# A change to a kernel

A Trainium2 kernel in raw Bass. Each change is traced through the code before it is run; then its result is given, and at the end why.

## The inputs

From the reference program:

~~~python
kernel_name = 'mk_seq_postln_d1_jaxref_r8_49c361'
_drawn_inputs = setup_inputs
def setup_inputs(seed: int=0):
    np.random.seed(seed)
    _w = jnp.asarray
    def _L0_attn_setup():
        import jax, jax.numpy as jnp
        import numpy as np
        N_HEAD = 16
        N_EMBED = 256
        N_BLOCK = 256
        THETA = 10000.0
        def _rope_cos_sin(n_head, head_dim):
            freqs = THETA ** (-(jnp.arange(0, head_dim, 2, dtype=jnp.float32) / head_dim))
            t = jnp.arange(n_head, dtype=jnp.float32)
            ang = jnp.outer(t, freqs)
            return (jnp.cos(ang)[None, :, None, :], jnp.sin(ang)[None, :, None, :])
        def _apply_rope(x, cos, sin):
            B, H, T, hd = x.shape
            xp = x.reshape(B, H, T, hd // 2, 2)
            a, b = (xp[..., 0], xp[..., 1])
            out = jnp.stack([a * cos - b * sin, a * sin + b * cos], axis=-1)
            return out.reshape(B, H, T, hd)
        key = jax.random.key(seed)
        ks = jax.random.split(key, 5)
        E = N_EMBED
        x = jax.random.normal(ks[0], (2, 256, E), dtype=jnp.float32)
        s = 1.0 / np.sqrt(E)
        w_attn = jax.random.normal(ks[1], (E, 3 * E), dtype=jnp.float32) * s
        b_attn = jnp.zeros((3 * E,), dtype=jnp.float32)
        w_proj = jax.random.normal(ks[2], (E, E), dtype=jnp.float32) * s
        b_proj = jnp.zeros((E,), dtype=jnp.float32)
        return {'x': x, 'w_attn': w_attn, 'b_attn': b_attn, 'w_proj': w_proj, 'b_proj': b_proj}
    _L0_attn_in = _L0_attn_setup()
    def _L0_ffn_setup():
        import jax, jax.numpy as jnp
        import numpy as np
        D_MODEL = 256
        FFN = 512
        N_EXPERTS = 8
        TOP_K = 2
        key = jax.random.key(seed)
        k1, k2, k3, k4 = jax.random.split(key, 4)
        scale = 0.02
        hidden_states = jax.random.normal(k1, (4, 128, D_MODEL), dtype=jnp.float32)
        router_w = jax.random.normal(k2, (N_EXPERTS, D_MODEL), dtype=jnp.float32) * scale
        ws = jax.random.normal(k3, (N_EXPERTS, 2 * FFN, D_MODEL), dtype=jnp.float32) * scale
        w2s = jax.random.normal(k4, (N_EXPERTS, D_MODEL, FFN), dtype=jnp.float32) * scale
        return {'hidden_states': hidden_states, 'router_w': router_w, 'ws': ws, 'w2s': w2s}
    _L0_ffn_in = _L0_ffn_setup()
    _d = {'L0_attn_x': _L0_attn_in['x'], 'L0_attn_w_attn': _L0_attn_in['w_attn'], 'L0_attn_b_attn': _L0_attn_in['b_attn'], 'L0_attn_w_proj': _L0_attn_in['w_proj'], 'L0_attn_b_proj': _L0_attn_in['b_proj'], 'L0_ffn_router_w': _L0_ffn_in['router_w'], 'L0_ffn_ws': _L0_ffn_in['ws'], 'L0_ffn_w2s': _L0_ffn_in['w2s']}
    _x0 = _d['L0_attn_x']
    _d['L0_attn_x'] = jax.random.normal(jax.random.fold_in(jax.random.key(seed), 1), (4, 512, 256), dtype=_x0.dtype)
    del _x0
    return _d
def setup_inputs(seed=0):
    import zlib
    import numpy as np
    out = dict(_drawn_inputs(seed))
    spreads = {'L0_attn_b_attn': (0.0, 0.751), 'L0_attn_b_proj': (0.0, 0.1)}
    factors = {'L0_ffn_router_w': 3.812, 'L0_ffn_ws': 3.319, 'L0_ffn_w2s': 3.322}
    for name, (base, spread) in spreads.items():
        noise = np.random.default_rng([zlib.crc32(name.encode()), seed]).standard_normal(out[name].shape)
        drawn = base * np.exp(spread * noise) if base else spread * noise
        out[name] = jnp.asarray(drawn.astype(out[name].dtype))
    for name, factor in factors.items():
        out[name] = (out[name] * factor).astype(out[name].dtype)
    return out
~~~

## The kernel

This version passes the check below. Parts that the changes do not touch are left out, as marked.

~~~python
import concourse.bass as bass
from concourse import mybir
from contextlib import ExitStack
import numpy as np
F32 = mybir.dt.float32
BF16 = mybir.dt.bfloat16
F16 = mybir.dt.float16
I32 = mybir.dt.int32
U32 = mybir.dt.uint32
ALU = mybir.AluOpType
ACT = mybir.ActivationFunctionType
AX = mybir.AxisListType
P = 128
B, T, E = 4, 512, 256
H, HD = 16, 16
NTOK = B * T
NTT = NTOK // P
TT = T // P
KC = E // P
NG = 4
GH = H // NG
# ... lines 22 to 28 left out
MPARTS = 2
SKM = SK + MPARTS * GH
NX, FF, TOPK = 8, 512, 2
REGION = NTOK
NTILES = NTOK * TOPK // P + NX - 1
TRIO = 3
NTAB = P
NLIST = NTILES + TRIO
NEARLY = ((B - 1) * T * TOPK - NX * (P - 1) + P - 1) // P
NLATE = NTILES - NEARLY
NSLOT = P
NCOL = NX * (REGION // P) + NTILES
ROW = E + TOPK
EPS = 1e-5
LOW = -3e38
XSCALE = 2.0 ** 11
WSCALE = 2.0 ** 15
# ... lines 46 to 51 stand in the diff
        self.n = 0
    def step(self):
        self.n += 1
        return self.n
def block_kernel(nc, x, xT, w_attn, b_attn, w_proj, b_proj, router_wT, w1T, w2T, cos_sin, cf, cb, kones, tokid, unused, out):
    ctx = ExitStack()
    with ctx:
        def sb(name, shape, dt=F32):
            return ctx.enter_context(nc.sbuf_tensor(name, shape, dt))
        def sem(name):
            return ctx.enter_context(nc.semaphore(name))
# ... lines 63 to 66 left out
        acc_dram = dram("sum_rows", (NTOK + P, E), F32)
        W1 = sb("W1", [P, SPARE + NUNIT * UNIT])
        w1h = W1[:, :].bitcast(F16)
# ... lines 70 to 76 left out
        WP = sb("WP", [P, 2, E])
        RW = sb("RW", [P, KC, NX])
        BP = sb("BP", [P, E])
        VR = sb("VR", [P, NTT, E])
        X1 = sb("X1", [P, TT, E])
        X1S = sb("X1S", [P, TT, ROW])
        X1P = X1S[:, :, 0:E].bitcast(F16)
        X1W = X1S[:, :, E:ROW]
        IDH = sb("IDH", [P, P], F16)
# ... lines 86 to 91 stand in the diff
        SW = sb("SW", [P, 1])
        CW = sb("CW", [P, 1])
        TOK = sb("TOK", [P, NTT], I32)
        TAB = sb("TAB", [1, 2, NLIST], I32)
        DUMP = sb("DUMP", [P, 2], I32)
        KQ = [sb(f"KQ{g}", [P, 2, GH, T], BF16) for g in range(NG)]
        K, Q = ([KQ[g][:, n, :, :] for g in range(NG)] for n in range(2))
        W2 = [KQ[g][:, :, :, :].rearrange("p a h t -> p (a h t)").bitcast(F32) for g in range(2)]
        W2 += [sb(f"W2{g}", [P, NX * E])[:, :] for g in range(2, 4)]
        VA = [sb(f"VA{p}", [P, TT, GH, 2 * HD]) for p in range(2)]
        O = sb("O", [P, T])
        PT = [sb(f"PT{n}", [P, 2 * T]) for n in range(NTG)]
        RC = sb("RC", [P, TT, GH, 1])
        AO = sb("AO", [P, TT, E])
        MX = [sb(f"MX{p}", [P, GH, TT]) for p in range(2)]
        NM = sb("NM", [P, 2, TT, GH])
        NP = [sb(f"NP{p}", [P, TT, MPARTS * GH], BF16) for p in range(2)]
        XB = sb("XB", [P, TT, E])
# ... lines 110 to 113 left out
        MHALF = sb("MHALF", [P, 1])
# ... lines 115 to 149 left out
        BC = sb("BC", [P, 4])
        ONE = sb("ONE", [P, 1])
        EX0 = sb("EX0", [P, 1])
        XGR = [Q[3].rearrange("p h t -> p (h t)").bitcast(F32)[:, ROW * n:ROW * n + ROW] for n in range(3)]
        XG = [rows[:, 0:E].bitcast(F16) for rows in XGR]
        XGW = [rows[:, E:ROW] for rows in XGR]
        XGT = [PT[1][:, 256 * n:256 * n + 256].bitcast(F16).rearrange("p (r k t) -> p r k t", r=2, k=KC) for n in range(3)]
# ... lines 157 to 162 stand in the diff
        WS = sb("WS", [P, NTILES])
        NF = sb("NF", [P, NX])
        GE = sb("GE", [P, NX, 16])
        NT = sb("NT", [P, NX])
        CT = sb("CT", [P, NX])
        FT = sb("FT", [P, NX])
        TAKEN = sb("TAKEN", [P, NX])
# ... lines 170 to 176 left out
        PS = ctx.enter_context(nc.psum_tensor("PS", [P, 8, 512], F32))
        bank = [PS[:, n, :] for n in range(8)]
        Sb = [bank[0], bank[1]]
        STb = [PS[:, 2 + 2 * n:4 + 2 * n, :] for n in range(2)]
        Ob = bank[6]
        MISC = bank[7]
        Ot = MISC.rearrange("p (i h d) -> p i h d", i=TT, h=GH)
        maxb = Ob.bitcast(BF16)
        s_zero, s_wv, s_bqk, s_bv = sem("s_zero"), sem("s_wv"), sem("s_bqk"), sem("s_bv")
        s_wqk = [sem(f"s_wqk{k}") for k in range(KC)]
        s_const, s_rope, s_x = sem("s_const"), sem("s_rope"), [sem(f"s_x{b}") for b in range(B)]
        s_sync = {n: sem("a_" + n) for n in ("init", "one", "dve", "wr", "bias", "bc", "ps", "vps", "qf", "h", "r", "m", "l", "v", "rb")}
        a = s_sync
# ... lines 190 to 205 stand in the diff
        V_AFTER = ((0, 1), (2, 3), (4, 5), (6, 7))
        def rope_views(k):
            pair = WA[:, k, 0:2 * E].rearrange("p (q f two) -> p two q f", two=2, q=2)
            turned = WR[:, k, 0:2 * E].rearrange("p (w two f h) -> p two w h f", two=2, f=HD // 2, h=GH)
            return [[pair[:, n, :, :] for n in range(2)], [turned[:, n, :, :, :] for n in range(2)],
                    [RT[:, n, :].unsqueeze(1).broadcast_to([P, 2, P]) for n in range(2)]]
# ... lines 212 to 214 left out
        def _(sp):
# ... lines 216 to 218 left out
            for k in range(KC):
                sp.dma_start(WA[:, k, 0:2 * E], w_attn[k * P:(k + 1) * P, 0:2 * E]).then_inc(s_wqk[k], 16)
            sp.dma_start(WA[0:1, 2, 0:2 * E], b_attn[0:2 * E].unsqueeze(0)).then_inc(s_bqk, 16)
            load_x(0)
            sp.dma_start(WA[:, 0:2, 2 * E:3 * E], w_attn[:, 2 * E:3 * E].rearrange("(k p) f -> p k f", p=P)).then_inc(s_wv, 16)
            sp.dma_start(WA[:, 2, 2 * E:3 * E], b_attn[2 * E:3 * E].partition_broadcast(P)).then_inc(s_bv, 16)
# ... lines 225 to 227 left out
            sp.dma_start(x1_dram[NTOK:NTOK + P, :], AO[:, 0:2, :].rearrange("p n f -> p (n f)")[:, 0:ROW]).then_inc(s_zero, 16)
            sp.dma_start(acc_dram[NTOK:NTOK + P, :], AO[:, 0, :]).then_inc(s_zero, 16)
        @block.scalar
        def _(act):
# ... lines 232 to 234 left out
            for g in range(NG):
                act.dma_start(K[g][SK:SKM, :, :], kones[0:MPARTS * GH]).then_inc(s_const, 16)
# ... lines 237 to 241 left out
            def middle_part(b, c):
                act.wait_ge(a["r"], 4 * b + c + 1)
                act.activation(PB[c][:, 1, :], R1[c], ACT.Copy).then_inc(a["m"], 1)
            act.wait_ge(a["bc"], 1)
            for b in range(B):
                for c in range(4):
# ... lines 248 to 250 left out
                    act.activation(QF[c], bank[c], ACT.Identity, bias=BC[:, c:c + 1]).then_inc(a["qf"], 1)
# ... lines 252 to 254 left out
                    act.activation(PB[c][:, 0, :], QF[c], ACT.Copy).then_inc(a["h"], 1)
# ... lines 256 to 259 left out
        def _(dve):
            t = Tally()
            def link(ins):
                ins.then_inc(a["dve"], 1)
                dve.wait_ge(a["dve"], t.step())
            dve.memset(AO[:, 0:2, :], 0.0).then_inc(a["init"], 1)
            dve.memset(ONE[:, :], 1.0).then_inc(a["one"], 1)
            dve.memset(MHALF[:, :], -0.5)
# ... lines 268 to 273 stand in the diff
            dve.wait_ge(s_rope, 16)
            for k in range(KC):
                dve.wait_ge(s_wqk[k], 16)
                tmp = [RTMP[:, n, :].rearrange("p (q f) -> p q f", q=2) for n in range(4)]
                (even, odd), (reven, rodd), (cos, sin) = rope_views(k)
                if k:
                    dve.wait_ge(a["wr"], k)
                dve.tensor_tensor(tmp[0], even, cos, ALU.mult)
                dve.tensor_tensor(tmp[1], odd, sin, ALU.mult)
                dve.tensor_tensor(tmp[2], even, sin, ALU.mult)
                link(dve.tensor_tensor(tmp[3], odd, cos, ALU.mult))
                dve.tensor_tensor(reven, heads(tmp[0]), heads(tmp[1]), ALU.subtract)
                dve.tensor_tensor(rodd, heads(tmp[2]), heads(tmp[3]), ALU.add).then_inc(a["wr"], 1)
# ... lines 287 to 290 left out
            dve.tensor_tensor(tmp[0], even, cos, ALU.mult)
            dve.tensor_tensor(tmp[1], odd, sin, ALU.mult)
# ... lines 293 to 295 left out
            dve.tensor_tensor(rodd, heads(tmp[2]), heads(tmp[3]), ALU.add).then_inc(a["rb"], 1)
            dve.wait_ge(a["bias"], 1)
            dve.tensor_copy(BC[:, :], MISC[:, 0:4]).then_inc(a["bc"], 1)
            def values(v):
                dve.wait_ge(a["vps"], v + 1)
                dve.tensor_tensor(VR[:, 2 * v:2 * v + 2, :], bank[4 + v % 3].rearrange("p (n f) -> p n f", n=2),
                                  WA[:, 2, 2 * E:3 * E].unsqueeze(1).broadcast_to([P, 2, E]), ALU.add).then_inc(a["v"], 1)
            def last_part(b, c):
                dve.wait_ge(a["m"], 4 * b + c + 1)
                dve.tensor_tensor(PB[c][:, 2, :], R1[c], PB[c][:, 1, :], ALU.subtract).then_inc(a["l"], 1)
            dve.wait_ge(s_bv, 16)
            for b in range(B):
                for c in range(4):
                    dve.wait_ge(a["h"], 4 * b + c + 1)
                    dve.tensor_tensor(R1[c], QF[c], PB[c][:, 0, :], ALU.subtract).then_inc(a["r"], 1)
# ... lines 311 to 393 left out
        TB = bank[5:7]
# ... lines 395 to 403 left out
        def _(sp):
            def load_unit(b, g):
                u = b * NG + g
                after(early(b, g, NG), (sp, s["ST"], (u - NG) * NTG + NTG))
                for which, dst, runs in ((1, K[g], KRUNS), (0, Q[g], QRUNS)):
                    for r, part, count in runs:
                        sp.dma_start(dst[r * HD:(r + count) * HD, :, :].rearrange("p h t -> p (h t)"),
                                     qk_dram[which, b, g, part:part + count, :, :, :].rearrange("r d h t -> (r d) (h t)")).then_inc(s_kq[g], 16)
            def load_w1(n):
                at = n * 4 * UNIT
                sp.dma_start(W1[:, SPARE + at:SPARE + at + 4 * UNIT], w1T[:, at:at + 4 * UNIT]).then_inc(s_w1[n], 16)
# ... lines 415 to 430 left out
            def load_w2(n):
                sp.dma_start(W2[n], w2T[:, n * NX * E:(n + 1) * NX * E]).then_inc(s_w, 16)
# ... lines 433 to 441 left out
        def _(pool):
            t = Tally()
            def link(ins):
                ins.then_inc(s["pool"], 1)
                settle(pool, s["pool"], t.step())
# ... lines 447 to 454 left out
            def maxima(b, g):
# ... lines 456 to 458 left out
                part = [NP[p][:, :, r * GH:(r + 1) * GH] for r in range(MPARTS)]
                pool.tensor_scalar(NM[:, 0, :, :], m, -1.0, None, ALU.mult)
                link(pool.tensor_scalar(part[0], m, -1.0, None, ALU.mult))
                pool.tensor_tensor(part[1], NM[:, 0, :, :], part[0], ALU.subtract).then_inc(s["np"], 1)
                settle(pool, s["np"], u + 1)
            def inverse_std(b, h):
# ... lines 465 to 467 left out
                pool.tensor_tensor(RS[:, two, :], VE[:, two, :], MHALF[:, :].unsqueeze(1).broadcast_to([P, 2, 1]), ALU.pow).then_inc(s["rs"], 1)
# ... lines 469 to 473 left out
            def x1_low(b):
                pool.wait_ge(s["x1"], b * 2 + 2)
                pool.wait_ge(s["xh"], b + 1)
                pool.tensor_tensor(X1P[:, :, E:2 * E], X1[:, :, :], X1P[:, :, 0:E], ALU.subtract).then_inc(s["xl"], 1)
            def residual(b):
                after(early(b, 0, 1), (pool, s_x1w, b * 16))
                settle(pool, s_xb, b * 16 + 16)
                pool.tensor_tensor(XB[:, :, :], XB[:, :, :], BP[:, :].unsqueeze(1).broadcast_to([P, TT, E]), ALU.add).then_inc(s["xb"], 1)
            def scales():
                pool.wait_ge(s["f2"], 1)
                pool.tensor_tensor(ROOT[0][:, :], F2[1][:, :], MHALF[:, :], ALU.pow)
                pool.tensor_tensor(ROOT[1][:, :], F2[1][:, :], HALF[:, :], ALU.pow).then_inc(s["root"], 1)
                pool.wait_ge(s["root"], 1)
                pool.tensor_scalar(SW[:, :], ROOT[0][:, :], WSCALE, None, ALU.mult).then_inc(s["sc"], 1)
                pool.tensor_scalar(CW[:, :], ROOT[1][:, :], 1.0 / (WSCALE * XSCALE), None, ALU.mult).then_inc(s["sc"], 1)
                pool.wait_ge(s["sc"], 2)
            def weights_low(u):
                pool.wait_ge(s["hi"], u + 1)
                link(pool.tensor_scalar(WLO[:, :], W1[:, SPARE + u * UNIT:SPARE + (u + 1) * UNIT], SW[:, :], None, ALU.mult))
                pool.tensor_tensor(w1h[:, (2 * u + 1) * UNIT:(2 * u + 2) * UNIT], WLO[:, :], w1h[:, 2 * u * UNIT:(2 * u + 1) * UNIT],
                                   ALU.subtract).then_inc(s["lop"], 1)
                pool.wait_ge(s["lop"], on_pool(u))
# ... lines 496 to 530 left out
            def pick(j):
                column = pool.value_load(TAB[0:1, 0, j:j + 1], min_val=0, max_val=NCOL - 1)
                pool.tensor_copy(IDXA[:, j, :], TD[:, bass.ds(column, 1), :].rearrange("p o c -> p (o c)")).then_inc(s["cp"], 1)
            def gather(j):
                q = j % TRIO
                pool.wait_ge(s["cp"], j + 1)
                if j >= TRIO:
                    pool.wait_ge(f["xt"], j - TRIO + 1)
# ... lines 539 to 544 stand in the diff
                    pool.wait_ge(s_acc, j * 16)
                pool.indirect_dma_start(acc_dram, bass.IndirectOffsetOnAxis(ap=IDXA[:, j, 0:1], axis=0), YS[j % TRIO], None,
                                        compute_op=ALU.add).then_inc(s_acc, 16)
            pool.wait_ge(s["tab"], 1)
            pool.wait_ge(s["dec"], 1)
            for j in range(TRIO):
                pick(j)
# ... lines 552 to 555 left out
            for j in range(TRIO):
                gather(j)
            for j in range(NTILES):
                n = j + TRIO
                for m in (TRIO + 2 * j, TRIO + 2 * j + 1):
                    if m < NEARLY:
                        pick(m)
                if n == NEARLY:
                    pool.wait_ge(s["tab"], 2)
                    pool.wait_ge(s["dec"], 2)
                    pool.wait_ge(s_rows, 16 * B)
                    pool.wait_ge(s_x1w, 16 * B)
                if n < NTILES:
                    if n >= NEARLY:
                        pick(n)
# ... lines 571 to 576 stand in the diff
            add_result(NTILES - 1)
        @block.scalar
        def _(act):
            def exps(b, k, n):
                v = b * NG + k - 2
                act.wait_ge(s["ST"], v * NTG + n + 1)
                after(early(b, k, 3), (act, s["pv"], (v - 1) * 3 + (1, 1, 2, 2, 3)[n]))
                act.activation(PT[n][:, :], STb[slot_of(k, n)].rearrange("p a n -> p (a n)"), ACT.Exp).then_inc(s["exp"], 1)
            def outputs(b, k):
                act.wait_ge(s["pv"], (b * NG + k - 3) * 3 + 3)
                act.activation(O[:, :], Ob, ACT.Copy).then_inc(s["ocp"], 1)
            def ao_columns(b, h, src):
                act.wait_ge(s["at"], b * 2 + h + 1)
                act.activation(XT1[:, 2 * h:2 * h + 2, :, :].rearrange("p n k t -> p (n k t)"), src, ACT.Copy).then_inc(s["atc"], 1)
            def x1_columns(b, h, src):
                act.wait_ge(s["tp"], b * 2 + h + 1)
                act.activation(XT1[:, 2 * h:2 * h + 2, :, :].rearrange("p n k t -> p (n k t)"), src, ACT.Copy, scale=1.0 / XSCALE).then_inc(s["xt"], 1)
# ... lines 594 to 596 left out
            def max_rows(b, k):
                u, g = b * NG + k, (k - 1) % NG
                act.wait_ge(s["mt"], u)
                act.activation(Q[g][SK:SKM, :, :], maxb[SK:SKM, 0:T].unsqueeze(1).broadcast_to([MPARTS * GH, GH, T]),
                               ACT.Copy).then_inc(s["qm"], 1)
            def squares(c):
# ... lines 603 to 605 left out
                act.activation(W1[:, 0:SPARE], W1[:, bass.ds(SPARE + c * 2 * UNIT, 2 * UNIT)], ACT.Square,
                               accum_out=SQ[:, bass.ds(c, 1)]).then_inc(s["sq"], 1)
            def weights_high(units):
                for u in range(*units):
                    if u == 0:
                        act.wait_ge(s["sc"], 2)
                    if u - 2 in POOL_UNITS:
                        act.wait_ge(s["lop"], on_pool(u - 2))
                    elif u >= 2:
                        act.wait_ge(s["lo"], u - 1 - on_pool(u - 2))
                    act.activation(w1h[:, 2 * u * UNIT:(2 * u + 1) * UNIT], W1[:, SPARE + u * UNIT:SPARE + (u + 1) * UNIT], ACT.Copy,
                                   scale=SW[:, :]).then_inc(s["hi"], 1)
            def x1_high(b):
# ... lines 619 to 621 left out
                act.activation(X1P[:, :, 0:E], X1[:, :, :], ACT.Copy).then_inc(s["xh"], 1)
            def store_rows(b):
                act.wait_ge(s["xl"], b + 1)
                act.wait_ge(s["wts"], b + 1)
                act.dma_start(x1_dram[b * T:(b + 1) * T, :].rearrange("(n p) f -> p n f", p=P), X1S[:, :, :]).then_inc(s_rows, 16)
            def store_x1(b):
                act.wait_ge(s["x1"], b * 2 + 2)
                act.dma_start(acc_dram[bass.ds(b * T, T), :].rearrange("(n p) f -> p n f", p=P), X1[:, :, :]).then_inc(s_x1w, 16)
# ... lines 630 to 666 left out
            def columns(j):
                act.wait_ge(f["xt"], j + 1)
                act.activation(XGT[j % TRIO].rearrange("p r k t -> p (r k t)"), XPh[:, 0:2 * E], ACT.Copy).then_inc(f["xgt"], 1)
            def silu(j):
                act.wait_ge(f["g"], j + 1)
                act.activation(SIL, G, ACT.Silu, scale=CW[:, :]).then_inc(f["sil"], 1)
            def result(j):
                act.wait_ge(f["yp"], j + 1)
                act.wait_ge(f["ws"], j + 1)
# ... lines 676 to 687 stand in the diff
                if j == 3:
                    for h in range(2):
                        x1_columns(B - 1, h, TB[h])
                    x1_high(B - 1)
                elif j == 4:
                    store_x1(B - 1)
                elif j == 5:
# ... lines 695 to 701 stand in the diff
            def link(ins):
                ins.then_inc(s["dve"], 1)
                settle(dve, s["dve"], t.step())
            def reduces(b, k, n):
                u, p = b * NG + k, k % 2
                settle(dve, s["S"], u * NSG + n + 1)
                if n == 0:
                    after(early(b, k, 2), (dve, s["np"], u - 1))
                for h, i, at in granule(n):
                    w = (i + 1) * P
                    src = Sb[n % 2][:, at:at + w]
                    last = dve.tensor_tensor_reduce(src, src, maskS[:, TT * P - w:], 1.0, LOW, ALU.add, ALU.max, MX[p][:, h, i:i + 1])
                last.then_inc(s["Sf"], 1)
            def normalise(b, k):
                w, g = b * NG + k - 3, (k - 3) % NG
                dve.wait_ge(s["ot"], w + 1)
                dve.reciprocal(RC[:, :, :, :], Ot[:, :, :, HD:HD + 1]).then_inc(s["rc"], 1)
                dve.wait_ge(s["rc"], w + 1)
                if k == 3 and not early(b, k, NG):
                    dve.wait_ge(s["at"], b * 2)
                dve.tensor_tensor(AO[:, :, g * GH * HD:(g + 1) * GH * HD].rearrange("p i (h d) -> p i h d", d=HD), Ot[:, :, :, 0:HD],
                                  RC[:, :, :, :].broadcast_to([P, TT, GH, HD]), ALU.mult).then_inc(s["nrm"], 1)
            def post(b, h, src):
# ... lines 725 to 728 left out
                dve.tensor_tensor(XB[:, two, :], src.rearrange("p (n f) -> p n f", n=2), XB[:, two, :], ALU.add).then_inc(s["res"], 1)
# ... lines 730 to 735 left out
                last.then_inc(s["var"], 1)
# ... lines 737 to 740 left out
            def route(r, part):
# ... lines 742 to 754 left out
                elif part == 3:
                    settle(dve, s["dve"], done["index"])
                    dve.tensor_tensor(DL[:, :], MVX[:, :, 1], MVX[:, :, 0], ALU.subtract).then_inc(s["dl"], 1)
# ... lines 758 to 764 left out
                elif part == 5:
                    settle(dve, s["dve"], done["hot"])
                    dve.tensor_tensor(MC[:, :, :], OH[0][:, :, :], OH[1][:, :, :], ALU.add).then_inc(s["mc"], 1)
                elif part == 6:
                    dve.wait_ge(s["rkp"], r + 1)
                    dve.tensor_tensor(RK[:, :, :], MISC[:, 0:TT * NX].rearrange("p (n e) -> p n e", e=NX),
                                      ebase8.unsqueeze(1).broadcast_to([P, TT, NX]), ALU.add).then_inc(s["rk"], 1)
# ... lines 772 to 787 left out
                elif part == 9:
# ... lines 789 to 793 left out
                    dve.tensor_tensor(X1W[:, :, 1], X1W[:, :, 0], EX[:, :], ALU.mult).then_inc(s["wts"], 1)
                    done["count"] = mark(dve.tensor_reduce(MSUM[:, :], MC[:, :, :].rearrange("p n e -> p e n"), AX.X, ALU.add))
                elif part == 10:
                    settle(dve, s["dve"], done["count"])
                    dve.tensor_tensor(MRUN[:, :], MRUN[:, :], MSUM[:, :], ALU.add).then_inc(s["mrun"], 1)
# ... lines 799 to 804 left out
                elif part in (12, 13):
# ... lines 806 to 809 left out
                    if part == 13:
                        last.then_inc(s["ab"], 1)
                elif part == 14:
                    src = {B - 2: bank[1], B - 1: TB[0]}.get(r, MISC)[:, 0:P]
                    dve.wait_ge(s["tm"], r + 1)
                    done["shift"] = mark(dve.tensor_scalar(SHIFT[:, :], src, 0.5, 2.0 * (r * T - NTOK) - 256.0, ALU.is_gt, ALU.mult))
                    dve.tensor_tensor(ACC[:, 0:P], src, ACC[:, 0:P], ALU.add).then_inc(s["tacc"], 1)
                    dve.wait_ge(s["tacc"], r + 1)
                    settle(dve, s["dve"], done["shift"])
                    done["acc"] = mark(dve.tensor_tensor(ACC[:, 0:P], ACC[:, 0:P], SHIFT[:, :], ALU.add))
                elif part == 15:
                    settle(dve, s["dve"], done["acc"])
                    if r == B - 1:
                        dve.wait_ge(s["cp"], NEARLY)
# ... lines 824 to 827 left out
                    dve.tensor_scalar(TD[:, :, 0], CODE[:, :], 1, None, ALU.arith_shift_right).then_inc(s["dec"], 1)
            def weights_low(units):
                for u in units:
                    dve.wait_ge(s["hi"], u + 1)
                    dve.scalar_tensor_tensor(w1h[:, (2 * u + 1) * UNIT:(2 * u + 2) * UNIT], W1[:, SPARE + u * UNIT:SPARE + (u + 1) * UNIT], SW[:, :],
                                             w1h[:, 2 * u * UNIT:(2 * u + 1) * UNIT], ALU.mult, ALU.subtract).then_inc(s["lo"], 1)
            def early_table():
                dve.wait_ge(s["cnt"], 1)
# ... lines 836 to 856 left out
            def entries(first, count):
                link(dve.scalar_tensor_tensor(RJ[:, 0:count], EJ[:, 0:count], float(REGION // P), PJ[:, 0:count], ALU.mult, ALU.add))
                link(dve.tensor_copy(TAB[:, 0, first:first + count], RJ[:, 0:count]))
                dve.tensor_scalar(TAB[:, 1, first:first + count], EJ[:, 0:count], float(NX - 1), None, ALU.min).then_inc(s["tab"], 1)
            def late_table(part):
                if part == 0:
                    dve.wait_ge(s["cnt"], 2)
# ... lines 864 to 882 left out
            def x1_low(b):
                settle(dve, s["xh"], b + 1)
                dve.tensor_tensor(X1P[:, :, E:2 * E], X1[:, :, :], X1P[:, :, 0:E], ALU.subtract).then_inc(s["xl"], 1)
# ... lines 886 to 907 left out
            for k in range(TOPK):
                dve.tensor_scalar(TL[:, :, k], TF[:, :], 2.0, 256.0 + k, ALU.mult, ALU.add)
            dve.tensor_scalar(ACC[:, 0:P], ONESF[:, :], DF[:, :], None, ALU.mult)
            link(dve.tensor_scalar(ACC[:, P:NCOL], ONESF[:, 0:NTILES], DF[:, :], None, ALU.mult))
# ... lines 912 to 916 left out
            for b in range(2, B):
                for k in range(NG):
                    if (b, k) == (2, 0):
                        dve.wait_ge(s["sqp"], 1)
                        link(dve.tensor_reduce(F2[0][:, :], bank[0][:, 0:KC * NX], AX.X, ALU.add))
                        dve.tensor_scalar(F2[1][:, :], F2[0][:, :], 1e-30, None, ALU.max).then_inc(s["f2"], 1)
                    step(b, k)
            for k in range(3):
                step(B, k, tails=False)
# ... lines 926 to 932 stand in the diff
                dve.wait_ge(f["sil"], j + 1)
                dve.wait_ge(f["u"], j + 1)
                if j:
                    dve.wait_ge(f["th"], j)
                dve.scalar_tensor_tensor(HH, U, CW[:, :], SIL, ALU.mult, ALU.mult).then_inc(f["h"], 1)
                if j == 0:
                    post(B - 1, 1, TB[1])
                dve.wait_ge(f["th"], j + 1)
                if j:
                    dve.wait_ge(f["yp"], j)
                dve.tensor_copy(HT.rearrange("p k t -> p (k t)"), HP).then_inc(f["ht"], 1)
                if j == 4:
                    x1_low(B - 1)
                    for part in range(4):
                        route(B - 1, part)
                elif j == 5:
                    for part in range(4, 6):
                        route(B - 1, part)
                elif j == 6:
                    for part in range(6, 11):
                        route(B - 1, part)
                elif j == 7:
                    for part in range(11, 14):
                        route(B - 1, part)
                elif j == 8:
                    route(B - 1, 14)
                    late_table(0)
                elif 9 <= j < 13:
# ... lines 961 to 966 stand in the diff
            def S(b, k, n):
                u, p = b * NG + k, k
                if n == 0:
                    pe.wait_ge(s_kq[k], (b + 1) * (16 * (len(QRUNS) + len(KRUNS))))
                after(early(b, k, 1) and n < 2, (pe, s["Sf"], u * NSG + n - 1))
                dst = Sb[n % 2]
                for h, i, at in granule(n):
                    w = (i + 1) * P
                    last = mm(dst[:, at:at + w], Q[p][0:SK, h, i * P:(i + 1) * P], K[p][0:SK, h, 0:w], start=True, stop=True)
# ... lines 976 to 980 left out
            def ST(b, k, n):
# ... lines 982 to 985 left out
                for h in range(GH):
                    for j in range(TT):
                        gr, bk, at = where(h, j)
# ... lines 989 to 994 left out
            def PV(b, k, n, lag=2):
# ... lines 996 to 1003 left out
                for j in ((0,), (1, 3), (2,))[n]:
                    for h in range(GH):
                        gr, bk, at = where(h, j)
# ... lines 1007 to 1023 left out
            def ao_T(b, h, last_reader, dst=MISC):
# ... lines 1025 to 1029 left out
                last.then_inc(s["at"], 1)
# ... lines 1031 to 1044 left out
            def logits(b, last_reader):
                if last_reader:
                    pe.wait_ge(*last_reader)
                for n in range(TT):
                    if n % 2 == 0 and not last_reader:
                        pe.wait_ge(s["xt"], b * 2 + n // 2 + 1)
# ... lines 1051 to 1064 left out
            def slots(r, dst, reader):
                pe.wait_ge(*reader)
                pe.wait_ge(s["ab"], r + 1)
                for i in range(TT * TOPK):
                    last = mm(dst[:, 0:P], A16[:, i, :], B16[:, i, :], start=(i == 0), stop=(i == TT * TOPK - 1))
                last.then_inc(s["tm"], 1)
            def step(b, k, tails=True, routing=True):
# ... lines 1072 to 1080 left out
                for n in range(NSG):
# ... lines 1082 to 1114 left out
                    if last_steps(b) and (k, n) == END_COUNT_AT:
                        pe.wait_ge(s["mrun"], B)
                        pe.wait_ge(s["Sf"], NU * NSG)
                        mm(bank[0][:, 0:NX], onesb, MRUN[:, :], start=True, stop=True).then_inc(s["cnt"], 1)
# ... lines 1119 to 1125 left out
            for b in range(2, B):
                for k in range(NG):
                    if (b, k) == (2, 0):
                        pe.wait_ge(s["sq"], KC * NX + 1)
                        pe.wait_ge(s["Sf"], b * NG * NSG)
                        mm(bank[0][:, 0:KC * NX], ONESF[:, :], SQ[:, :], start=True, stop=True).then_inc(s["sqp"], 1)
                        pe.wait_ge(s["f2"], 1)
# ... lines 1133 to 1136 left out
            def expert(j):
                return pe.value_load(TAB[0:1, 1, j:j + 1], min_val=0, max_val=NX - 1)
            def rows_T(j):
                pe.wait_ge(s_g[j % TRIO], nth(j))
                if j:
                    pe.wait_ge(f["xgt"], j)
                for k in range(2 * KC):
                    last = nc.tensor.transpose(XPh[:, k * P:(k + 1) * P], XG[j % TRIO][:, k * P:(k + 1) * P], IDH[:, :])
                last.then_inc(f["xt"], 1)
            def half(j, e, dst, n, done):
                for k in range(KC):
                    for x_part, w_part in ((0, 0), (0, 1), (1, 0)):
                        at = (e + k * NX) * (4 * UNIT) + (2 * n + w_part) * UNIT
                        last = mm(dst, XGT[j % TRIO][:, x_part, k, :], w1h[:, bass.ds(at, UNIT)], start=(k == x_part == w_part == 0), stop=(k == KC - 1 and x_part == 1))
                last.then_inc(done, 1)
            def gate(j, e):
                pe.wait_ge(f["xgt"], j + 1)
                if j:
                    pe.wait_ge(f["sil"], j)
                half(j, e, G, 0, f["g"])
            def up(j, e):
                if j:
                    pe.wait_ge(f["h"], j)
                half(j, e, U, 1, f["u"])
            def hidden_T(j):
                pe.wait_ge(f["h"], j + 1)
                if j:
                    pe.wait_ge(f["ht"], j)
                for k in range(FF // P):
                    last = nc.tensor.transpose(HP[:, k * P:(k + 1) * P], HH[:, k * P:(k + 1) * P], ident)
                last.then_inc(f["th"], 1)
            def down(j, e):
                pe.wait_ge(f["ht"], j + 1)
                if j:
                    pe.wait_ge(f["ys"], j)
# ... lines 1172 to 1177 stand in the diff
            rows_T(0)
            for h in range(2):
                ao_T(r, h, (s["nrm"], NU), TB[h])
# ... lines 1181 to 1193 stand in the diff
                if j == 0:
                    out_proj(r, 1, (s["atc"], r * 2 + 2), TB[1])
                if j:
                    down(j - 1, e_before)
                if j == 3:
                    for h in range(2):
                        x1_T(r, h, None, TB[h])
                elif j == 4:
                    logits(r, None)
                elif j == 6:
                    ranks(r, (s["lg"], B))
                elif j == 8:
                    slots(r, TB[0], (s["xt"], B * 2))
# ... lines 1207 to 1221 stand in the diff
        @block.sync
        def _(sp):
            sp.wait_ge(s_acc, 16 * NTILES)
            for q in range(TRIO):
                sp.wait_ge(s_g[q], 16 * (NTILES // TRIO))
            for c in range(NCHUNK):
# ... lines 1228 to 1233 left out
        def _(pool):
            for c in range(NCHUNK):
                row = slice(c * CTILES, (c + 1) * CTILES)
                pool.wait_ge(d["ve"], c + 1)
                pool.tensor_tensor(RSA[:, row, :], VEA[:, row, :], MHALF[:, :].unsqueeze(1).broadcast_to([P, CTILES, 1]), ALU.pow).then_inc(d["rs"], 1)
        @block.vector
        def _(dve):
            def statistics(c):
# ... lines 1242 to 1248 left out
                last.then_inc(d["var"], 1)
                dve.wait_ge(d["var"], c + 1)
                row = slice(c * CTILES, (c + 1) * CTILES)
                dve.tensor_scalar(VEA[:, row, :], MVA[:, row, 1:2], EPS * XSCALE ** 2, None, ALU.add).then_inc(d["ve"], 1)
            def shift(c):
                row = slice(c * CTILES, (c + 1) * CTILES)
                dve.wait_ge(d["rs"], c + 1)
                dve.scalar_tensor_tensor(NMA[:, row, :], MVA[:, row, 0:1], -1.0, RSA[:, row, :], ALU.mult, ALU.mult).then_inc(d["nm"], 1)
# ... lines 1257 to 1313 left out
~~~

## The check

Each version is built for the chip and then run in the instruction-level simulator with its race detector on. The run must end, and the outputs must be finite and agree with the reference within bounds. A version can fail by a data race, a semaphore race, a deadlock, NaN or inf, wrong values, a read of memory that it has not written, or a refusal by the build. The simulator fills memory that was never written with NaN and refuses most reads of bytes that still belong to an earlier tile.

## Change 1, to the kernel above

~~~diff
--- before.py
+++ after.py
@@ -46,6 +46,10 @@
 UNIT = FF
 NUNIT = KC * NX * 2
 SPARE = 2 * UNIT
+SPLIT_FROM = 17
+NSPLIT = NTILES - SPLIT_FROM
+HSCALE = 2.0 ** -14
+N2 = FF // P * NX * E // 512
 NSG, NTG = 10, 5
 class Tally:
     def __init__(self):
@@ -86,6 +90,12 @@
         ONESF = sb("ONESF", [P, P])
         SQ = sb("SQ", [P, KC * NX])
         WLO = sb("WLO", [P, UNIT])
+        SQ2 = sb("SQ2", [P, N2 // 2])
+        F22 = [sb(f"F22{n}", [P, 1]) for n in range(2)]
+        ROOT2 = [sb(f"ROOT2{n}", [P, 1]) for n in range(2)]
+        SW2 = sb("SW2", [P, 1])
+        CC = sb("CC", [P, 1])
+        HM, HB, RI, WS2 = (sb(n, [P, NSPLIT]) for n in ("HM", "HB", "RI", "WS2"))
         F2 = [sb(f"F2{n}", [P, 1]) for n in range(2)]
         ROOT = [sb(f"ROOT{n}", [P, 1]) for n in range(2)]
         HALF = sb("HALF", [P, 1])
@@ -157,6 +167,12 @@
         SIL, HH = PT[2][:, 0:512], PT[2][:, 512:1024]
         HT = PT[3][:, 0:512].rearrange("p (k t) -> p k t", k=4)
         YS = [PT[4][:, 256 * n:256 * n + 256] for n in range(3)]
+        JUNK = PT[0][:, :]
+        HHI, HLO = (PT[0][:, 256 * n:256 * n + 256].bitcast(F16) for n in range(2))
+        HTH = PT[0][:, 512:1024].bitcast(F16).rearrange("p (r k t) -> p r k t", r=2, k=FF // P)
+        W2H = [VR[:, :, :].rearrange("p n f -> p (n f)")[:, 1024 * k:1024 * k + 1024].bitcast(F16) for k in range(FF // P)]
+        W2L = [v.rearrange("p h t -> p (h t)").bitcast(F16) for v in (K[2], Q[2], K[3])]
+        W2L += [AO[:, :, :].rearrange("p n f -> p (n f)").bitcast(F16)]
         IDXA = sb("IDXA", [P, NTILES, 1 + TOPK], I32)
         PICK = IDXA[:, :, :].bitcast(F32)
         WT = sb("WT", [P, TOPK])
@@ -190,16 +206,18 @@
         s_pb = [sem(f"s_pb{c}") for c in range(4)]
         names = ("S", "Sf", "np", "pool", "qm", "ST", "exp", "pv", "va", "ocp", "ot", "rc", "nrm",
                  "mt", "at", "atc", "ap", "res", "x1", "xb", "tp", "xt", "lgp", "lg", "mc", "rkp", "rk", "mrun", "dve", "dl", "ex",
-                 "ab", "tm", "tacc", "dec", "cp", "cnt", "var", "rs", "wts", "tab", "xh", "xl", "sq", "sqp", "f2", "root", "sc", "hi", "lo", "lop")
+                 "ab", "tm", "tacc", "dec", "cp", "cnt", "var", "rs", "wts", "tab", "xh", "xl", "sq", "sqp", "f2", "root", "sc", "hi", "lo", "lop",
+                 "sq2", "sqp2", "f22", "root2", "sc2", "hi2", "lo2")
         s = {n: sem("b_" + n) for n in names}
         s_kq = [sem(f"s_kq{g}") for g in range(NG)]
         s_w1 = [sem(f"s_w1{n}") for n in range(NUNIT // 4)]
         s_xb, s_x1w, s_rows, s_w = sem("s_xb"), sem("s_x1w"), sem("s_rows"), sem("s_w")
-        f = {n: sem("c_" + n) for n in ("xt", "xgt", "g", "u", "sil", "h", "th", "ht", "yp", "ys", "ws")}
+        f = {n: sem("c_" + n) for n in ("xt", "xgt", "g", "u", "sil", "h", "th", "ht", "yp", "ys", "ws", "ri", "hhi", "hlo", "ws2", "th2", "hta", "htd")}
         s_g = [sem(f"s_xg{q}") for q in range(TRIO)]
         s_acc = sem("s_acc")
         G, U, XP, HP, YP = bank[0], bank[1], bank[2], bank[3], bank[4]
         XPh = XP.bitcast(F16)
+        HPh = [b.bitcast(F16)[:, 0:FF] for b in (HP, bank[5])]
         def nth(j):
             return 16 * (j // TRIO + 1)
         block = ctx.enter_context(nc.Block())
@@ -268,6 +286,7 @@
             dve.memset(HALF[:, :], 0.5)
             dve.memset(ONESF[:, :], 1.0)
             dve.memset(SQ[:, :], 0.0).then_inc(s["sq"], 1)
+            dve.memset(SQ2[:, :], 0.0).then_inc(s["sq2"], 1)
             dve.memset(MRUN[:, :], 0.0).then_inc(s["mrun"], 1)
             for p in range(2):
                 dve.memset(VA[p][:, :, :, :], float(E) ** 0.5)
@@ -539,6 +558,13 @@
                     pool.wait_ge(f["ws"], j - TRIO + 1)
                 rows = x1_dram[0:(B - 1) * T, :] if j < NEARLY else x1_dram
                 pool.indirect_dma_start(XGR[q], None, rows, bass.IndirectOffsetOnAxis(ap=IDXA[:, j, 0:1], axis=0)).then_inc(s_g[q], 16)
+            def down_scales():
+                pool.wait_ge(s["f22"], 1)
+                pool.tensor_tensor(ROOT2[0][:, :], F22[1][:, :], MHALF[:, :], ALU.pow)
+                pool.tensor_tensor(ROOT2[1][:, :], F22[1][:, :], HALF[:, :], ALU.pow).then_inc(s["root2"], 1)
+                pool.wait_ge(s["root2"], 1)
+                pool.tensor_scalar(SW2[:, :], ROOT2[0][:, :], WSCALE, None, ALU.mult).then_inc(s["sc2"], 1)
+                pool.tensor_scalar(CC[:, :], ROOT2[1][:, :], 1.0 / WSCALE, None, ALU.mult).then_inc(s["sc2"], 1)
             def add_result(j):
                 pool.wait_ge(f["ys"], j + 1)
                 if j:
@@ -571,6 +597,8 @@
                     gather(n)
                 if j:
                     add_result(j - 1)
+                if j == 5 + 1:
+                    down_scales()
                 if j < 2:
                     inverse_std(B - 1, j)
                     normal_rows(B - 1, j)
@@ -676,12 +704,32 @@
                 if j >= TRIO:
                     act.wait_ge(s_acc, (j - TRIO + 1) * 16)
                 act.activation(YS[j % TRIO], YP[:, 0:E], ACT.Copy, scale=WS[:, j:j + 1]).then_inc(f["ys"], 1)
+            def down_squares(c):
+                act.wait_ge(s["sq2"], c + 1)
+                act.activation(JUNK, W2[c // 2][:, c % 2 * 1024:c % 2 * 1024 + 1024], ACT.Square,
+                               accum_out=SQ2[:, c:c + 1]).then_inc(s["sq2"], 1)
+            def down_high(u):
+                act.wait_ge(s["sc2"], 2)
+                act.activation(W2H[u // 4][:, u % 4 * 512:u % 4 * 512 + 512], W2[u // 4][:, u % 4 * 512:u % 4 * 512 + 512], ACT.Copy,
+                               scale=SW2[:, :]).then_inc(s["hi2"], 1)
+            def hidden_high(j):
+                i = j - SPLIT_FROM
+                act.wait_ge(f["ri"], i + 1)
+                act.activation(HHI, HH, ACT.Copy, scale=RI[:, i:i + 1]).then_inc(f["hhi"], 1)
+            def hidden_columns(j):
+                act.wait_ge(f["th2"], j - SPLIT_FROM + 1)
+                act.wait_ge(f["yp"], j)
+                act.activation(HTH[:, 0, :, :].rearrange("p k t -> p (k t)"), HPh[0], ACT.Copy).then_inc(f["hta"], 1)
+            def split_result(j):
+                act.wait_ge(f["yp"], j + 1)
+                act.wait_ge(f["ws2"], j - SPLIT_FROM + 1)
+                act.wait_ge(s_acc, (j - TRIO + 1) * 16)
+                act.activation(YS[j % TRIO], YP[:, 0:E], ACT.Copy, scale=WS2[:, j - SPLIT_FROM:j - SPLIT_FROM + 1]).then_inc(f["ys"], 1)
             columns(0)
             for h in range(2):
                 ao_columns(B - 1, h, TB[h])
-            for j in range(NTILES):
-                if j + 1 < NTILES:
-                    columns(j + 1)
+            for j in range(SPLIT_FROM):
+                columns(j + 1)
                 silu(j)
                 if j:
                     result(j - 1)
@@ -695,7 +743,27 @@
                     gate_exp(B - 1)
                 elif j == 7:
                     store_rows(B - 1)
-            result(NTILES - 1)
+                if 1 <= j < 1 + N2 // 4:
+                    for c in range(2 * (j - 1), 2 * (j - 1) + 2):
+                        down_squares(c)
+                if 7 <= j < 7 + N2 // 2:
+                    for u in range(2 * (j - 7), 2 * (j - 7) + 2):
+                        down_high(u)
+            for j in range(SPLIT_FROM, NTILES):
+                act.wait_ge(f["h"], j)
+                silu(j)
+                if j == SPLIT_FROM:
+                    result(j - 1)
+                elif j >= SPLIT_FROM + 2:
+                    split_result(j - 2)
+                if j + 1 < NTILES:
+                    columns(j + 1)
+                if j > SPLIT_FROM:
+                    hidden_columns(j - 1)
+                hidden_high(j)
+            split_result(NTILES - 2)
+            hidden_columns(NTILES - 1)
+            split_result(NTILES - 1)
         @block.vector
         def _(dve):
             t = Tally()
@@ -926,7 +994,36 @@
             def combine_weight(j):
                 dve.wait_ge(s_g[j % TRIO], nth(j))
                 dve.tensor_tensor_reduce(WT[:, :], XGW[j % TRIO], PICK[:, j, 1:1 + TOPK], 1.0, 0.0, ALU.mult, ALU.add, WS[:, j:j + 1]).then_inc(f["ws"], 1)
-            for j in range(NTILES):
+            def down_low(u):
+                at = slice(u % 4 * 512, u % 4 * 512 + 512)
+                dve.wait_ge(s["hi2"], u + 1)
+                dve.scalar_tensor_tensor(W2L[u // 4][:, at], W2[u // 4][:, at], SW2[:, :], W2H[u // 4][:, at],
+                                         ALU.mult, ALU.subtract).then_inc(s["lo2"], 1)
+            def hidden(j):
+                i = j - SPLIT_FROM
+                combine_weight(j)
+                dve.wait_ge(f["sil"], j + 1)
+                dve.wait_ge(f["u"], j + 1)
+                if i == 0:
+                    dve.wait_ge(f["th"], SPLIT_FROM)
+                else:
+                    dve.wait_ge(f["hlo"], i)
+                dve.scalar_tensor_tensor(HH, U, CW[:, :], SIL, ALU.mult, ALU.mult).then_inc(f["h"], 1)
+                dve.wait_ge(f["h"], j + 1)
+                link(dve.tensor_reduce(HM[:, i:i + 1], HH, AX.X, ALU.max, apply_absolute_value=True))
+                link(dve.tensor_scalar(HB[:, i:i + 1], HM[:, i:i + 1], 1e-30, HSCALE, ALU.max, ALU.mult))
+                dve.reciprocal(RI[:, i:i + 1], HB[:, i:i + 1]).then_inc(f["ri"], 1)
+                dve.wait_ge(f["ws"], j + 1)
+                dve.scalar_tensor_tensor(WS2[:, i:i + 1], WS[:, j:j + 1], HB[:, i:i + 1], CC[:, :], ALU.mult, ALU.mult).then_inc(f["ws2"], 1)
+            def hidden_low(j):
+                i = j - SPLIT_FROM
+                dve.wait_ge(f["hhi"], i + 1)
+                dve.scalar_tensor_tensor(HLO, HH, RI[:, i:i + 1], HHI, ALU.mult, ALU.subtract).then_inc(f["hlo"], 1)
+            def hidden_columns(j):
+                dve.wait_ge(f["th2"], j - SPLIT_FROM + 1)
+                dve.wait_ge(f["yp"], j)
+                dve.tensor_copy(HTH[:, 1, :, :].rearrange("p k t -> p (k t)"), HPh[1]).then_inc(f["htd"], 1)
+            for j in range(SPLIT_FROM):
                 combine_weight(j)
                 if j == 0:
                     post(B - 1, 0, TB[0])
@@ -961,6 +1058,20 @@
                     if j == 11:
                         route(B - 1, 15)
                     late_table(j - 8)
+                if j == 5:
+                    dve.wait_ge(s["sqp2"], 1)
+                    link(dve.tensor_reduce(F22[0][:, :], TB[1][:, 0:N2 // 2], AX.X, ALU.add))
+                    dve.tensor_scalar(F22[1][:, :], F22[0][:, :], 1e-30, None, ALU.max).then_inc(s["f22"], 1)
+                if 9 <= j < 9 + N2 // 2:
+                    for u in range(2 * (j - 9), 2 * (j - 9) + 2):
+                        down_low(u)
+            dve.wait_ge(s["sc2"], 2)
+            for j in range(SPLIT_FROM, NTILES):
+                hidden(j)
+                if j > SPLIT_FROM:
+                    hidden_columns(j - 1)
+                hidden_low(j)
+            hidden_columns(NTILES - 1)
         @block.tensor
         def _(pe):
             mm = nc.tensor.matmul
@@ -1172,6 +1283,31 @@
                 for k in range(FF // P):
                     last = mm(YP[:, 0:E], HT[:, k, :], W2[k][:, bass.ds(e * E, E)], start=(k == 0), stop=(k == FF // P - 1))
                 last.then_inc(f["yp"], 1)
+            def split_hidden_T(j):
+                i = j - SPLIT_FROM
+                if i:
+                    pe.wait_ge(f["hta"], i)
+                    pe.wait_ge(f["htd"], i)
+                else:
+                    pe.wait_ge(f["ht"], SPLIT_FROM)
+                pe.wait_ge(f["hhi"], i + 1)
+                pe.wait_ge(f["hlo"], i + 1)
+                for r, part in enumerate((HHI, HLO)):
+                    for k in range(FF // P):
+                        last = nc.tensor.transpose(HPh[r][:, k * P:(k + 1) * P], part[:, k * P:(k + 1) * P], IDH[:, :])
+                last.then_inc(f["th2"], 1)
+            def split_down(j, e):
+                i = j - SPLIT_FROM
+                pe.wait_ge(f["hta"], i + 1)
+                pe.wait_ge(f["htd"], i + 1)
+                pe.wait_ge(f["ys"], j)
+                if i == 0:
+                    pe.wait_ge(s["lo2"], N2)
+                for k in range(FF // P):
+                    for h_part, w_part in ((0, W2H), (0, W2L), (1, W2H)):
+                        last = mm(YP[:, 0:E], HTH[:, h_part, k, :], w_part[k][:, bass.ds(e * E, E)],
+                                  start=(k == 0 and h_part == 0 and w_part is W2H), stop=(k == FF // P - 1 and h_part == 1))
+                last.then_inc(f["yp"], 1)
             pe.wait_ge(s["tab"], 1)
             pe.wait_ge(s_w, 16 * (FF // P))
             pe.wait_ge(s["exp"], NU * NTG)
@@ -1181,13 +1317,10 @@
             pe.wait_ge(s["lop"], len(POOL_UNITS))
             pe.wait_ge(s["lo"], NUNIT - len(POOL_UNITS))
             e_before = None
-            for j in range(NTILES):
-                if j == NEARLY:
-                    pe.wait_ge(s["tab"], 2)
+            for j in range(SPLIT_FROM):
                 e = expert(j)
                 gate(j, e)
-                if j + 1 < NTILES:
-                    rows_T(j + 1)
+                rows_T(j + 1)
                 if j == 0:
                     out_proj(r, 0, (s["atc"], r * 2 + 1), TB[0])
                 up(j, e)
@@ -1207,15 +1340,37 @@
                     pe.wait_ge(s["rk"], B)
                     pe.wait_ge(s["mrun"], B + 1)
                     mm(MISC[:, 0:NX], onesb, MRUN[:, :], start=True, stop=True).then_inc(s["cnt"], 1)
+                if j == 5:
+                    pe.wait_ge(s["xt"], B * 2)
+                    pe.wait_ge(s["sq2"], N2 // 2 + 1)
+                    mm(TB[1][:, 0:N2 // 2], ONESF[:, :], SQ2[:, :], start=True, stop=True).then_inc(s["sqp2"], 1)
                 hidden_T(j)
                 e_before = e
-            down(NTILES - 1, e_before)
+            experts = [None, e_before]
+            for j in range(SPLIT_FROM, NTILES):
+                if j == NEARLY:
+                    pe.wait_ge(s["tab"], 2)
+                e = expert(j)
+                gate(j, e)
+                if j == SPLIT_FROM:
+                    down(j - 1, experts[1])
+                elif j >= SPLIT_FROM + 2:
+                    split_down(j - 2, experts[0])
+                if j + 1 < NTILES:
+                    rows_T(j + 1)
+                up(j, e)
+                if j > SPLIT_FROM:
+                    split_hidden_T(j - 1)
+                experts = [experts[1], e]
+            split_down(NTILES - 2, experts[0])
+            split_hidden_T(NTILES - 1)
+            split_down(NTILES - 1, experts[1])
         d = {n: sem("d_" + n) for n in ("stat", "var", "ve", "rs", "nm", "out")}
         CTILES = 2
         NCHUNK = NTT // CTILES
         s_in, s_out = [sem(f"s_in{c}") for c in range(NCHUNK)], sem("s_out")
         YB = [PT[c // 2][:, c % 2 * CTILES * E:(c % 2 + 1) * CTILES * E].rearrange("p (n f) -> p n f", n=CTILES) for c in range(NCHUNK)]
-        END = K[3].rearrange("p h t -> p (h t)").bitcast(F32)
+        END = O[:, :]
         ST = END[:, 0:96].rearrange("p (n k) -> p n k", k=6)
         MVA = END[:, 96:128].rearrange("p (n k) -> p n k", k=2)
         VEA, RSA, NMA = (END[:, 128 + 16 * n:144 + 16 * n].unsqueeze(2) for n in range(3))
~~~

### Trace

1. Hunks in order.
- Constants: SPLIT_FROM=17, NSPLIT, HSCALE, N2.
- New SBUF columns: SQ2, F22, ROOT2, SW2, CC, HM, HB, RI, WS2.
- Aliases: JUNK, HHI, HLO and HTH in PT[0]; W2H in VR; W2L in K[2], Q[2], K[3], AO.
- New semaphores; HPh = fp16 views of banks 3 and 5.
- DVE memset of SQ2, incrementing sq2.
- Pool `down_scales` at j=6.
- ACT helpers; the loop splits at 17.
- DVE helpers; the loop splits at 17.
- PE `split_hidden_T`, `split_down`, a sum matmul into TB[1], and a tail loop.
- END moves from K[3] to O.

2. Constants. NTILES=32+7=39 and NSPLIT=22. NEARLY=(3072−1016+127)//128=17, so the wait `s["tab"], 2` still falls at j=17. N2=4·8·256/512=16.

3. Shapes. Each W2[k] is 2048 fp32. Each W2H[k] is 1024 fp32, or 2048 f16, and four of them fill VR's 4096 fp32. K[g] and Q[g] are 2048 bf16; AO is 1024 fp32, or 2048 f16. In PT[0], HHI takes 0:256, HLO 256:512, and HTH 512:1024 (1024 f16 = 2·4·128). END needs 176 columns and O has 512. All fit. W2[0:2] alias KQ[0:2] and XGR aliases Q[3], so neither overlaps W2L.

4. The sq2 chain. The memset gives 1. `down_squares(c)` waits for c+1, with c=0..7 over j=1..4, ending at 9. PE waits for 9 at j=5. Each wait also orders consecutive JUNK writes.

5. Is W2 loaded before ACT squares it? ACT has no `s_w` wait. However, `columns(0)` waits on `f["xt"]`≥1, which PE raises in `rows_T(0)` after `pe.wait_ge(s_w, 16 * (FF // P))`. The same PE prologue waits for `s["exp"]`≥NU·NTG, which covers the Exp writes to PT[0]. PE reads of PT[0] precede the transposes whose completion raises xt.

6. TB[1] (bank 6) at j=5. PE waits for `s["xt"]`≥8, the last `x1_columns` read. DVE reads the bank after sqp2. `slots` at j=8 targets TB[0], not TB[1]. No later printed line writes bank 6.

7. Progress around `down_scales`. PE j=5 needs `down_squares(7)` from ACT j=4. That iteration needs xt≥6, g≥5 and yp≥4. `rows_T(5)` and `down(3)` are issued in PE j=4, so all are met.
DVE j=5 waits on sqp2 after the copy that needs th≥6. PE issues the matmul before `hidden_T(5)`, so no cycle forms.
Pool j=6 runs gather(9), which needs xt≥7 and ws≥7. DVE reaches `combine_weight(6)` after f22. It then runs `add_result(5)` and waits on f22, already raised.
ACT needs sc2=2 at j=7, after `result(6)`, which needs s_acc≥64 from earlier Pool work.

8. Pool scales. `root2` orders the pow results before their readers. `sc2` is waited on only at 2, its final value. DVE `down_low` reads SW2 through hi2, behind ACT's sc2 wait. CC is read after `dve.wait_ge(s["sc2"], 2)`.

9. W2H and W2L overwrites. VR's readers lie in omitted lines of the attention phase; ACT j=7 is behind xt, and so behind PE's attention work.
AO is read by `ao_T(r, h)` on PE before gate(0). `down_low(12..15)` runs at DVE j=15,16 behind `f["sil"]`, which is behind g. K[2], Q[2] and K[3] were last read by PE score matmuls, which precede gate in matmul order. Q[2]'s `max_rows` writes precede silu on ACT.
hi2 reaches 16 at ACT j=14, and lo2 reaches 16 at DVE j=16. PE waits for 16 at `split_down(17)`.

10. Tail order, j=17.
- PE: gate(17), down(16), rows_T(18), up(17).
- ACT: wait h≥17, silu(17), result(16), columns(18), hidden_high(17).
- DVE: hidden(17), hidden_low(17).
`down(16)` needs ht≥17 and ys≥16, both from the head loops. `up(17)` needs h≥17. `hidden(17)` waits th≥17 before overwriting HH. `act.wait_ge(f["h"], j)` protects SIL against the previous DVE read.

11. j=18.
- PE: gate(18) needs sil≥18; then rows_T(19); up(18) needs h≥18; split_hidden_T(17) needs ht≥17, hhi≥1, hlo≥1.
- ACT: silu(18), columns(19), then hidden_columns(17), which needs th2≥1 and yp≥17, then hidden_high(18).
- DVE: hidden(18), hidden_columns(17), hidden_low(18).
Every wait is met by an earlier item.

12. Does `hidden_high(18)` overwrite HHI while it is still read? The PE read of HHI(17) ends at th2≥1, which ACT waited for just before. The DVE read ends at hlo≥1, which `hidden(18)` waited for before raising ri≥2. For HLO, DVE waited th2≥1 in `hidden_columns(17)`.

13. Does `hidden(18)` overwrite HH while ACT reads it? hlo≥1 follows `hidden_low(17)`, which waited hhi≥1. The reduce's own read of HH was linked. The first HHI write against the JUNK writes: c=7 raised sq2=9, then PE's sqp2, then DVE, then ri.

14. j=19 and banks. PE runs gate(19), then split_down(17), which needs hta≥1, htd≥1 and ys≥17 (result(16), ACT j=17). It raises yp to 18. ACT `split_result(17)` waits yp≥18, ws2≥1 and s_acc≥240, and raises ys to 18. `hidden_columns(18)` waits yp≥18 on both engines before rewriting HTH.
`split_hidden_T(18)` waits hta≥1 and htd≥1 before rewriting banks 3 and 5. ACT reads bank 3 and DVE reads bank 5, which are different banks, as the Trainium skill's "PSUM — Partial Sum Buffer" page requires.
Bank 5's earlier use is `route(B-1, 14)` at DVE j=8, linked before hlo.

15. End of the tail. PE j=38 runs split_down(36) and split_hidden_T(37). Afterwards split_down(37) needs hta≥21 and htd≥21 (j=38 on ACT and DVE) and ys≥37 (split_result(36)). split_hidden_T(38) needs hlo≥22. split_down(38) needs ys≥38 and hta≥22, in the order ACT issues them.
Pool gather(n) needs xt≥n−2 and ws≥n−2, and `add_result(j-1)` follows gather(j+3). PE j needs gather(j+1) from Pool iteration j−2, behind add_result(j−4), which is already done. `split_result(j-2)` needs add_result(j−5). No cycle forms.

16. Expert indices. Before j=17 the list is [None, e16]; after it [e16, e17]; after j=18 [e17, e18]. So j=19 uses e17, and the closing calls use e37 and e38. Three values are now live on PE instead of two, and the register allocation is not visible.

17. Same-engine reads on DVE. HM and HB are linked. RI is read by `hidden_low` behind hhi, which is behind ri. WS is read after the ws wait. The WT write in consecutive `combine_weight` calls of the tail loop is separated by `dve.wait_ge(f["ws"], j + 1)`.

18. Numerics. SW2=2^15/‖W2‖. With ‖W2‖≈1024·0.066≈68 the scale is about 480, so scaled weights are near 32, inside fp16. HHI peaks at 2^14. An all-zero row gives HB≈6e-35, RI≈1.6e34, finite, and products of 0.
WS2=WS·HB·CC undoes both scales. Dropping lo·lo costs about 2^-22. Padding rows depend on `x1_dram` contents, which the change leaves alone.

19. Operands. WS2 uses a `[P,1]` pointer scalar with SBUF inputs starting at partition 0. The fp16 transposes write even, aligned runs. The DVE copy has one PSUM input. The `apply_absolute_value` argument is new, and the Trainium skill does not say whether the builder accepts it.

20. END in O. O was last read in the attention phase, and the final block's work lies behind `s_acc`.

21. Weighing. No printed line shows an unordered pair, an ambiguous wait or a cycle. The riskiest new access is the HHI rewrite, closed by `act.wait_ge(f["th2"], ...)` and `dve.wait_ge(f["hlo"], i)`. Residual risk lies in the omitted VR readers, PE registers and the reduce argument. A pass is forecast.

Verdict before the run: it passes the check (chance of passing: 66 in 100).

### Result

The version passed the check. It also gave the right result on a Trainium2 chip.

## Why change 1 passed

A near version failed with a data race:

~~~text
PsumBankConflict: PSUM bank conflict (core 0): DVE READ(PS) and the earlier Activation READ(PS) both use PSUM bank 3, partitions 0-31, and nothing orders them: the earlier instruction is Activation instruction #337 and engine DVE is only synchronized with Activation instructions through #335.
Prior Instruction I-2698 : ACT Activation wait:S[c_yp]>=17 out=[dt.float16@PT0_set+1024:[[2048, 128], [1, 512]]] in=[dt.float16@PS_set+3072:[[8192, 128], [1, 512]], 0, 1, 0] func=ActivationFunctionType.Copy  update:S[c_hta]++1
[cut]
~~~

From that version to this one:

~~~diff
--- before.py
+++ after.py
@@ -218,5 +218,5 @@
         G, U, XP, HP, YP = bank[0], bank[1], bank[2], bank[3], bank[4]
         XPh = XP.bitcast(F16)
-        HPh = HP.bitcast(F16)
+        HPh = [b.bitcast(F16)[:, 0:FF] for b in (HP, bank[5])]
         def nth(j):
             return 16 * (j // TRIO + 1)
@@ -720,5 +720,5 @@
                 act.wait_ge(f["th2"], j - SPLIT_FROM + 1)
                 act.wait_ge(f["yp"], j)
-                act.activation(HTH[:, 0, :, :].rearrange("p k t -> p (k t)"), HPh[:, 0:512], ACT.Copy).then_inc(f["hta"], 1)
+                act.activation(HTH[:, 0, :, :].rearrange("p k t -> p (k t)"), HPh[0], ACT.Copy).then_inc(f["hta"], 1)
             def split_result(j):
                 act.wait_ge(f["yp"], j + 1)
@@ -1023,5 +1023,5 @@
                 dve.wait_ge(f["th2"], j - SPLIT_FROM + 1)
                 dve.wait_ge(f["yp"], j)
-                dve.tensor_copy(HTH[:, 1, :, :].rearrange("p k t -> p (k t)"), HPh[:, 512:1024]).then_inc(f["htd"], 1)
+                dve.tensor_copy(HTH[:, 1, :, :].rearrange("p k t -> p (k t)"), HPh[1]).then_inc(f["htd"], 1)
             for j in range(SPLIT_FROM):
                 combine_weight(j)
@@ -1295,6 +1295,5 @@
                 for r, part in enumerate((HHI, HLO)):
                     for k in range(FF // P):
-                        at = (r * (FF // P) + k) * P
-                        last = nc.tensor.transpose(HPh[:, at:at + P], part[:, k * P:(k + 1) * P], IDH[:, :])
+                        last = nc.tensor.transpose(HPh[r][:, k * P:(k + 1) * P], part[:, k * P:(k + 1) * P], IDH[:, :])
                 last.then_inc(f["th2"], 1)
             def split_down(j, e):
~~~

The most fragile place is the evacuation of the transposed hidden halves. After `split_hidden_T` raises `f["th2"]`, ACT's `hidden_columns` and DVE's `hidden_columns` both wait only on `f["th2"]` and `f["yp"]`. Neither waits on the other, so the two PSUM reads can overlap.

The line that keeps this right is `HPh = [b.bitcast(F16)[:, 0:FF] for b in (HP, bank[5])]`. ACT reads `HPh[0]` in bank 3 and DVE reads `HPh[1]` in bank 5.

The near version had `HPh = HP.bitcast(F16)`, with ACT reading `HPh[:, 0:512]` and DVE reading `HPh[:, 512:1024]`. These are disjoint columns of the same bank 3. The message names that pair: a DVE read and the ACT Copy I-2698, which waits `c_yp>=17` and raises `c_hta`. That is `hidden_columns(17)`, the first split tile.

The rule comes from the Trainium skill, "PSUM — Partial Sum Buffer". Two engines on one bank and quadrant collide, reads against reads and disjoint columns included. The message agrees with the page.

Bank 5 is free by then. Its earlier DVE read in `route(B - 1, 14)` is settled before `f["hlo"]` rises, and PE waits on `f["hta"]` and `f["htd"]` before it rewrites either bank.

The trace in hindsight. Step 14 decided it: "ACT reads bank 3 and DVE reads bank 5, which are different banks". Step 21 ranked the HHI rewrite as the riskiest access, while the near version's failure points at the paired `HPh` reads.

Step 9 rested on left-out readers of `VR`, step 16 on unseen register allocation, step 19 on the builder accepting `apply_absolute_value`, and step 20 on left-out uses of `O`. The pass settles these for the build and the race detector. The chip run gave the right result.

To carry over. When a PSUM evacuation is split between ScalarE and VectorE and both wait only on the same TensorE semaphore, check that their source operands lie in different banks. Disjoint columns of one bank over the same partitions still collide, even when both engines only read.
